# A change to a kernel

A Trainium2 kernel in raw Bass. Each change is traced through the code before it is run; then its result is given, and at the end why.

## The inputs

From the reference program:

~~~python
kernel_name = 'mk_xattn_ffn_d1_seqx_r4_8e1ab7'
~~~

The reference program's inputs, by name, type and shape:

~~~text
x: float32 [64, 256, 256]
ctx_1024: float32 [64, 120, 256]
L0_xattn_Wq: float32 [256, 256]
L0_xattn_bq: float32 [256]
L0_xattn_Wk: float32 [256, 256]
L0_xattn_bk: float32 [256]
L0_xattn_Wv: float32 [256, 256]
L0_xattn_bv: float32 [256]
L0_xattn_ln_gamma: float32 [256]
L0_xattn_ln_beta: float32 [256]
L0_ffn_gate_w: float32 [16, 256]
L0_ffn_expert_w: float32 [16, 256, 256]
L0_ffn_expert_b: float32 [16, 256]
~~~

## The kernel

This version passes the check below. Parts that the changes do not touch are left out, as marked.

~~~python
from contextlib import ExitStack
import concourse.bass as bass
from concourse import mybir
F32 = mybir.dt.float32
F32R = mybir.dt.float32r
BF16 = mybir.dt.bfloat16
I32 = mybir.dt.int32
U32 = mybir.dt.uint32
ALU = mybir.AluOpType
ACT = mybir.ActivationFunctionType
AX_X = mybir.AxisListType.X
P = 128
NB, S, D = 64, 256, 256
SC = 120
NH = 16
E = 16
NT = S // P
KC = D // P
TOK = NB * S
SCALE = (D // NH) ** -0.5
EPS = 1e-5
W0_COL, W1_COL, S_COL, ID_COL, POS_COL, RANK_COL, E0_COL, E1_COL = range(D, D + 8)
ROW = D + 8
FULL = D + ROW
# ... lines 25 to 28 left out
ROWS = SPARE + E * P
PAD_ID = TOK
OUT_ROWS = TOK + 2 * E * P
DUMP = TILES * P
LEAD, FILLS, FACTS = 12, 48, 8
V = 16
PAIRS = V // 2
# ... lines 36 to 42 stand in the diff
class Batch:
    def __init__(self, c):
        self.c = c
    def __sub__(self, n):
        return Batch(self.c - n)
    def __add__(self, n):
        return Batch(self.c + n)
    def exists(self):
        return 0 <= self.c < NB
    def times(self, k, plus=0):
# ... lines 53 to 57 left out
def settle(eng, passed):
    eng.sem_inc(passed, 1)
def dense_steps(step, low, high):
    for s in range(low, high):
        step(Batch(s))
def expert_bodies(eng, body, k, peel_first=0, peel_last=0):
    for i in range(peel_first):
        body(k, i)
    with eng.Fori(peel_first, TRIPS - peel_last) as i:
        body(k, i)
    for i in range(TRIPS - peel_last, TRIPS):
        body(k, i)
def pair_number(k, i, j):
    return i * PAIRS + (k * TRIPS * PAIRS + j)
def slot_uses(k, i, j, each, plus=0):
# ... lines 73 to 78 stand in the diff
        half = int(isinstance(i, int) and i * V >= P)
        row = (column * 2 + k) * 2 + half
        low = V - count if count > V // 2 else 0
        eng.load(regs[low:low + count], table[row:row + 1, bass.ds(i * V - half * P + low, count)])
        return [nc.snap(r, min_val=0, max_val=max_val) for r in regs[low:low + count]]
    return read
def build(nc, x, ctx_t, wkv_t, wq_t, gate_t, we_t, bkv, be, bq, gamma, beta, out):
    bins = [nc.dram_tensor("bins0", [ROWS, ROW], F32, kind="Internal").ap(),
            nc.dram_tensor("bins1", [DUMP + 2 * E * P, FULL], F32, kind="Internal").ap()]
# ... lines 88 to 90 left out
    with ExitStack() as ctx:
# ... lines 92 to 95 left out
        def sem(name):
            return ctx.enter_context(nc.semaphore(name))
        ident = sb("ident", [P, P])
        ones_row = sb("ones_row", [1, P])
        ones_bf = sb("ones_bf", [P, P], BF16)
        minus_ones = sb("minus_ones", [P, P])
        before = sb("before", [P, P], BF16)
        not_before = sb("not_before", [P, P], BF16)
        head_mask = sb("head_mask", [P, KC, P])
        iota_e = sb("iota_e", [P, E])
        id_step = sb("id_step", [P, NT], I32)
# ... lines 107 to 116 left out
        we_head = sb("we_head", [P, KC, E * D], F32R)
        we_rest = we[:].bitcast(F32R)
        we_sum = sb("we_sum", [P, 2, E * D // WE_PIECES])
        idle = sb("idle", [P, 2 * D], BF16)
# ... lines 121 to 158 left out
        cnt_i = sb("cnt_i", [P, 2, E], I32)
        tiles_i = sb("tiles_i", [P, 2, E], I32)
# ... lines 161 to 167 left out
        table = sb("table", [8, P], I32)
        base1 = sb("base1", [P, E])
        marks = sb("marks", [P, 2, 4, E])
        base_of = sb("base_of", [P, 4])
        row_in = sb("row_in", [P, V, FULL])
        row_flat = row_in[:].rearrange("p v r -> p (v r)")
        wkv = row_flat[:, 0:4 * D].rearrange("p (c n) -> p c n", c=KC)
        be_rows = row_flat[:, 4 * D:4 * D + E * D // 2].bitcast(BF16)
        put_at = sb("put_at", [P, V], I32)
        row_head = sb("row_head", [P, RB, 2, KC, P], F32R)
        row_rest = sb("row_rest", [P, RB, 2, KC, P], F32R)
        y = xh[:].rearrange("p a t d -> p (a t) d")[:, 0:V]
        ps_ht = ps("ps_ht", [P, KC, NT, P])
        ps_kv = ps("ps_kv", [P, 2 * D])
        ps_q = [ps(f"ps_q{n}", [P, 512]) for n in range(KC)]
        ps_mg = ps("ps_mg", [P, 512])
        ps_att = ps("ps_att", [P, NT, D])
        ps_h2t = ps("ps_h2t", [P, KC, NT, P])
        ps_rank = ps("ps_rank", [P, 512])
        ktv = ps_mg[:, 0:D]
        logits = ps_mg[:, D:D + NT * E].rearrange("p (t e) -> p t e", e=E)
        rank = ps_rank[:, 0:NT * 2 * E].rearrange("p (t c e) -> p t c e", t=NT, e=E)
        ps_rt = [ps_ht, ps_h2t] + [b[:].rearrange("p (t c n) -> p t c n", t=2, c=KC) for b in (ps_mg, ps_rank)]
        ps_y = [ps_att] + [b[:].rearrange("p (t d) -> p t d", t=2) for b in (ps_q[1], ps_kv, ps_q[0])]
        YB = len(ps_y)
        ps_fold = ps_ht[:].rearrange("p c t n -> p (c t n)")
        s_w = [sem(f"weights{n}_loaded") for n in range(4)]
        s_we = [sem(f"expert_weights_loaded{n}") for n in range(WE_PIECES)]
        s_whead = sem("weight_heads_ready")
        s_wrest = sem("weight_rests_ready")
        s_whalf = sem("weight_halves_added")
        s_wsum = sem("weight_column_sums_ready")
        s_fold = sem("weights_with_bias_ready")
        s_gsum = sem("gate_column_sums_ready")
# ... lines 202 to 205 left out
        s_passed = sem("passed_by_pool")
# ... lines 207 to 254 left out
        s_prk = sem("ranks_ready")
        s_pick = sem("rank_picked")
        s_pos = sem("positions_ready")
        s_end = sem("rank_ends_ready")
        s_tab = sem("table_step")
        s_found = sem("table_columns_ready")
# ... lines 261 to 266 stand in the diff
        s_py = sem("pair_multiplied")
        s_y = sem("pair_result_ready")
        s_loc = sem("second_position_step")
        s_part = [sem(f"partial_sums_loaded{n}") for n in range(PAIRS)]
        s_sum2 = sem("pair_rows_summed")
        s_put = [sem(f"pair_rows_put{n}") for n in range(PAIRS)]
# ... lines 273 to 277 left out
        def piece(n):
            return slice(n * E * D // WE_PIECES, (n + 1) * E * D // WE_PIECES)
        block = ctx.enter_context(nc.Block())
        @block.sync
        def _(sp):
            def load(b):
                n = b.buf(4)
                if b.c >= 4:
                    sp.wait_ge(s_xb, (b - 4).times(1, 1))
                    sp.wait_ge(s_h, (b - 4).times(1, 1))
                    sp.wait_ge(s_crest, (b - 4).times(1, 1))
                sp.dma_start(x_sb[:, n], batch_of(x_v, b)).then_inc(s_x[n], 16)
                sp.dma_start(c_sb[:, n], batch_of(ctx_t, b)).then_inc(s_c[n], 16)
            load(Batch(0))
            sp.dma_start(kv_bias[:], bkv.partition_broadcast(SC)).then_inc(s_w[1], 16)
            sp.dma_start(be_in[:], be.rearrange("(p n) -> p n", p=P)).then_inc(s_be_in, 16)
            sp.dma_start(wkv, wkv_t.rearrange("(c p) n -> p c n", p=P)).then_inc(s_w[0], 16)
            sp.dma_start(wq[:], wq_t.rearrange("(c p) n -> p c n", p=P)).then_inc(s_w[2], 16)
            sp.dma_start(bq_sb[:], bq).then_inc(s_w[2], 16)
            sp.dma_start(beta_sb[:], beta.partition_broadcast(P)).then_inc(s_w[3], 16)
            sp.dma_start(gamma_sb[:], gamma.partition_broadcast(P)).then_inc(s_w[3], 16)
            sp.dma_start(wg[:], gate_t.rearrange("(c p) n -> p c n", p=P)).then_inc(s_w[3], 16)
            load(Batch(1))
            load(Batch(2))
            sp.wait_ge(s_split, 5)
            sp.dma_start(parts_as_rows(be_dram), be_part[:]).then_inc(s_ebd, 16)
            load(Batch(3))
            sp.wait_ge(s_zero, 3)
            sp.wait_ge(s_ebd, 16)
            sp.dma_start(be_rows[0:65:32, :], be_dram).then_inc(s_eb, 16)
            def prepare_experts(step):
                for n in pieces(step, 4):
                    sp.dma_start(we[:, :, piece(n)],
                                 we_t.rearrange("(c p) n -> p c n", p=P)[:, :, piece(n)]
                                 ).then_inc(s_we[n], 16)
                if step >= LEAD - 4:
                    sp.wait_ge(s_const, 2)
                    q = step - (LEAD - 4)
                    spare = bins[0][SPARE + 4 * q * P:SPARE + 4 * (q + 1) * P, :].rearrange("(j p) d -> p j d", p=P)
                    sp.dma_start(spare[:, :, 0:D], zeros[:, 0:D].unsqueeze(1).to_broadcast([P, 4, D])
                                 ).then_inc(s_init, 16)
                    sp.dma_start(spare[:, :, D:ROW], pad_facts[:, 1, 4 * q:4 * q + 4, :]).then_inc(s_init, 16)
                if step == LEAD - 5:
                    sp.wait_ge(s_const, 2)
                    regions = bins[0][0:SPARE, :].rearrange("(r n) d -> n r d", n=REGION)
                    facts = pad_facts[:, 0].rearrange("p (r o) d -> p r o d", o=2)
                    for o, ends in enumerate((regions[0:PAD], regions[REGION - PAD:REGION])):
                        sp.dma_start(ends[:, :, 0:D], zeros[:, 0:D].unsqueeze(1).to_broadcast([P, E // 2, D])
                                     ).then_inc(s_init, 16)
                        sp.dma_start(ends[:, :, D:ROW], facts[:, :, o, :]).then_inc(s_init, 16)
            facts_of_all = pad_facts[:].rearrange("p a e d -> p (a e) d")
            def fill_second(n):
                j = n % FACTS
                rows1 = bins[1][n * FILL * P:(n + 1) * FILL * P, :].rearrange("(n p) d -> p n d", p=P)
                sp.dma_start(rows1[:, :, 0:2 * D], zeros[:].unsqueeze(1).to_broadcast([P, FILL, 2 * D])
                             ).then_inc(s_prefill, 16)
                sp.dma_start(rows1[:, :, 2 * D:FULL], facts_of_all[:, j * FILL:(j + 1) * FILL, :]
# ... lines 335 to 341 left out
                if LEAD <= s.c < LEAD + FILLS:
                    fill_second(s.c - LEAD)
            dense_steps(step, 0, NB)
            for n in range(4):
                sp.wait_ge(s_row[n], 32 * (NB // 4))
            sp.wait_ge(s_init, 2 * 16 * (E // 4 + 2))
# ... lines 348 to 377 stand in the diff
                        load_part(j, 0, FULL, s_in[j])
            expert_bodies(sp, load_first, 0, peel_first=1, peel_last=1)
            expert_bodies(sp, load_second, 1, peel_first=1)
            for j in range(PAIRS):
                sp.wait_ge(s_put[j], put_count(2, 0, j))
        @block.gpsimd
        def _(pool):
            steps = [0]
            def done(ins):
# ... lines 387 to 389 left out
            done(pool.memset(ident[:], 0.0))
            done(pool.affine_select(out=ident[:], in_=ident[:], compare_op=ALU.not_equal, fill=1.0, base=0,
                                    pattern=[[-1, P]], channel_multiplier=1))
            done(pool.memset(ones_bf[:], 1.0))
            done(pool.memset(ones_row[:], 1.0))
            done(pool.memset(minus_ones[:], -1.0))
            done(pool.affine_select(out=before[:], in_=ones_bf[:], compare_op=ALU.is_gt, fill=0.0, base=0,
                                    pattern=[[1, P]], channel_multiplier=-1))
            done(pool.affine_select(out=not_before[:], in_=ones_bf[:], compare_op=ALU.is_ge, fill=0.0, base=0,
# ... lines 399 to 401 left out
            done(pool.memset(head_mask[:], SCALE))
            done(pool.affine_select(out=mask, in_=mask, compare_op=ALU.is_ge, fill=0.0, base=0,
                                    pattern=[[0, KC], [-G, P // G], [0, G]], channel_multiplier=1))
            done(pool.affine_select(out=mask, in_=mask, compare_op=ALU.is_ge, fill=0.0, base=G - 1,
                                    pattern=[[0, KC], [G, P // G], [0, G]], channel_multiplier=-1))
            done(pool.iota(iota_e[:], [[1, E]], base=0, channel_multiplier=0,
                           allow_small_or_imprecise_dtypes=True))
            done(pool.iota(tile_no[:], [[P, 2]], base=0, channel_multiplier=1,
                           allow_small_or_imprecise_dtypes=True))
            done(pool.memset(bin_base[:], 0.0))
            base = bin_base[:].rearrange("p t c (r o) -> p t c r o", o=2)
            for t in range(NT):
                done(pool.iota(base[:, t, 0, :, 0], [[REGION, E // 2]], base=PAD, channel_multiplier=0,
# ... lines 415 to 424 left out
            def make_pads():
# ... lines 426 to 429 left out
                number = pad_facts[:].bitcast(I32)
# ... lines 431 to 433 left out
            def context_rest(b):
# ... lines 435 to 437 left out
                pool.tensor_tensor(c_rest[:, b.buf(2)], c_sb[:, b.buf(4)],
                                   c_head[:, b.buf(2)].bitcast(F32),
                                   ALU.subtract).then_inc(s_crest, 1)
            context_rest(Batch(0))
            def step(s):
# ... lines 443 to 447 left out
                if s.exists():
                    n = s.buf(2)
                    pool.wait_ge(s_x[s.buf(4)], s.uses(4, 16))
                    pool.tensor_tensor(x_beta[:, n], x_sb[:, s.buf(4)],
                                       beta_sb[:].unsqueeze(1).to_broadcast([P, NT, D]),
                                       ALU.add).then_inc(s_xb, 1)
                if s.c == 0:
                    make_pads()
                if s.c >= 1:
                    for n in pieces(s.c - 1, 1):
# ... lines 458 to 460 left out
                        pool.tensor_tensor(we_sum[:, n % 2], we[:, 0, piece(n)], we[:, 1, piece(n)],
                                           ALU.add).then_inc(s_whalf, 1)
                if s.c >= 4:
                    for n in pieces(s.c - 4, 1):
                        pool.wait_ge(s_whead, n + 1)
                        pool.tensor_tensor(we_rest[:, :, piece(n)], we[:, :, piece(n)],
                                           we_head[:, :, piece(n)].bitcast(F32),
                                           ALU.subtract).then_inc(s_wrest, 1)
                f = s - 3
                if f.exists():
                    r = rows[:, f.buf(4)]
                    if f.c >= 4:
                        pool.wait_ge(s_row[f.buf(4)], (f - 4).uses(4, 32))
                        ids = r[:, :, ID_COL].bitcast(I32)
                        pool.tensor_tensor(ids, ids, id_step[:], ALU.add).then_inc(s_id, 1)
                    pool.wait_ge(s_topi, f.times(1, 1))
                    pool.tensor_copy(r[:, :, E1_COL], top_i[:, f.buf(2), :, 1]).then_inc(s_e1, 1)
                    if f.c < NB - 1:
                        pool.wait_ge(s_w0, f.times(1, 1))
                        pool.tensor_tensor(r[:, :, W1_COL], r[:, :, W0_COL], exps[:, :, E + 1], ALU.mult).then_inc(s_w1, 1)
# ... lines 481 to 485 left out
                    for t in range(NT):
                        pool.indirect_dma_start(
                            out=bins[0], in_=r[:, t, :],
                            out_offset=bass.IndirectOffsetOnAxis(
                                ap=r[:, t, POS_COL:POS_COL + 1].bitcast(I32), axis=0),
                            in_offset=None).then_inc(s_row[f.buf(4)], 16)
            dense_steps(step, 0, NB + 3)
# ... lines 493 to 508 stand in the diff
            pe.matmul(ps_rank[:, 0:NT * 2 * E], ones_row[:], bin_base[0:1].rearrange("o t c e -> o (t c e)"),
                      start=True, stop=False, skip_group_check=True).then_inc(s_rank0, 1)
            def project_kv(s):
                pe.wait_ge(s_crest, s.times(1, 1))
                if s.c >= 1:
                    pe.wait_ge(s_kv, (s - 1).times(1, 1))
                elif s.c == 0:
                    pe.wait_ge(s_wkvr, 1)
                for c in range(KC):
                    head, rest = c_head[:, s.buf(2), c, :], c_rest[:, s.buf(2), c, :]
                    pe.matmul(ps_kv[0:SC, :], head, wkv_head[:, c, :], start=(c == 0), stop=False)
                    pe.matmul(ps_kv[0:SC, :], head, wkv_rest[:, c, :], start=False, stop=False)
                    mm = pe.matmul(ps_kv[0:SC, :], rest, wkv_head[:, c, :], start=False, stop=(c == KC - 1))
                mm.then_inc(s_pkv, 1)
            def attend(b):
# ... lines 524 to 527 left out
                for t in range(NT):
                    for c in range(KC):
                        mm = pe.matmul(ps_att[:, t, c * P:(c + 1) * P], q_t[:, c, t, :], kvm[:, c, :],
                                       start=True, stop=True)
                mm.then_inc(s_patt, 1)
            def transpose_h(b):
# ... lines 534 to 540 left out
                for c in range(KC):
                    for t in range(NT):
                        mm = pe.transpose(ps_ht[:, c, t, :], h[:, b.buf(4), t, c * P:(c + 1) * P], ident[:])
                mm.then_inc(s_pht, 1)
            def multiply_ktv(b):
# ... lines 546 to 548 left out
                for c in range(KC):
                    mm = pe.matmul(ktv[:, c * P:(c + 1) * P], kv[:, 0, c * P:(c + 1) * P],
                                   kv[:, 1, c * P:(c + 1) * P], start=True, stop=True)
                mm.then_inc(s_pm, 1)
            def project_q(b, dc):
# ... lines 554 to 559 left out
                for c in range(KC):
                    mm = pe.matmul(ps_q[dc][:, 0:S], wq[:, c, dc * P:(dc + 1) * P], h_t[:, c, :, :],
                                   start=(c == 0), stop=(c == KC - 1))
                mm.then_inc(s_pq, 1)
            def transpose_h2(b):
# ... lines 565 to 567 left out
                for c in range(KC):
                    for t in range(NT):
                        mm = pe.transpose(ps_h2t[:, c, t, :], rows[:, b.buf(4), t, c * P:(c + 1) * P], ident[:])
                mm.then_inc(s_ph2t, 1)
            def gate(b):
                pe.wait_ge(s_h2t, b.times(1, 1))
                pe.wait_ge(s_m, (b + 2).times(1, 1) if (b + 2).exists() else NB)
                if b.c >= NB - 2:
# ... lines 576 to 578 left out
                for t in range(NT):
                    for c in range(KC):
                        mm = pe.matmul(logits[:, t, :], h2_t[:, c, t, :], wg_centred[:, c, :],
                                       start=(c == 0), stop=(c == KC - 1))
                mm.then_inc(s_pg, 1)
# ... lines 584 to 586 left out
            def close_ranks(b):
                pe.wait_ge(s_pick, b.times(1, 1))
                counted(0, not_before, b, 0)
                counted(0, ones_bf, b, 1)
                return counted(1, not_before, b, 1)
            def rank_tokens(b):
# ... lines 593 to 596 left out
                counted(1, ones_bf, b, 0)
                counted(1, before, b, 1).then_inc(s_prk, 1)
            def sum_gate_columns(b):
                pe.wait_ge(s_w[3], 48)
                pe.wait_ge(s_ht, b.times(1, 1))
                for c in range(KC):
                    mm = pe.matmul(ps_fold[:, 0:E], minus_ones[:], wg[:, c, :], start=(c == 0), stop=(c == KC - 1))
                mm.then_inc(s_gsum, 1)
            def sum_columns(n, b):
                pe.wait_ge(s_whalf, n + 1)
                pe.wait_ge(s_ht, b.times(1, 1))
                if n == 0:
# ... lines 609 to 617 stand in the diff
                    project_q(s, 0)
                if (s - 3).exists():
# ... lines 620 to 625 stand in the diff
                if s.c == 1:
                    sum_gate_columns(s)
                if s.c >= 2:
                    for n in pieces(s.c - 2, 1):
                        sum_columns(n, s)
                if (s - 2).exists():
# ... lines 632 to 675 stand in the diff
            for k in range(2):
# ... lines 677 to 684 stand in the diff
            act.add_instruction(mybir.InstLoadActFuncSet(name=nc.get_next_instruction_name(),
                                                         act_func_set_id=LOG_EXP_SET, ins=[], outs=[]))
            act.wait_ge(s_zero, 1)
            def context_head(b):
                act.wait_ge(s_c[b.buf(4)], b.uses(4, 16))
                if b.c >= 2:
                    act.wait_ge(s_pkv, (b - 2).times(1, 1))
                act.activation(c_head[:, b.buf(2)], c_sb[:, b.buf(4)], ACT.Copy).then_inc(s_chead, 1)
            context_head(Batch(0))
            act.wait_ge(s_w[0], 16)
            act.activation(wkv_head[:], wkv, ACT.Copy).then_inc(s_wkvh, 1)
            def inverse_root(n, b):
                act.wait_ge(s_mv[n], b.times(1, 1))
                act.activation(lnv[:, n, :], st[:, n, b.buf(2), :, 2], ACT.Ln, bias=eps[:, 0:1],
                               scale=1.0 / D).then_inc(s_ln[n], 1)
                act.wait_ge(s_ln[n], b.times(1, 1))
                if n == 2:
                    act.activation(sigma[:], lnv[:, n, :], ACT.Exp, scale=0.5)
                act.activation(rstd[:, n, b.buf(2), :], lnv[:, n, :], ACT.Exp, scale=-0.5).then_inc(s_rstd[n], 1)
            def copy_q(b, dc):
# ... lines 705 to 709 left out
                act.activation(q_t[:, dc, :, :].rearrange("p t n -> p (t n)"), ps_q[dc][:, 0:S], ACT.Identity,
# ... lines 711 to 716 left out
            def shift_of_x1(b):
# ... lines 718 to 720 left out
                for t in range(NT):
                    a = act.activation(rows[:, b.buf(4), t, S_COL:S_COL + 1], st[:, 2, b.buf(2), t, 1:2], ACT.Identity,
# ... lines 723 to 739 left out
            def copy_h_t(b):
# ... lines 741 to 743 left out
                act.activation(h_t[:], ps_ht[:], ACT.Copy).then_inc(s_ht, 1)
            def copy_h2_t(b):
# ... lines 746 to 748 left out
                act.activation(h2_t[:], ps_h2t[:], ACT.Copy).then_inc(s_h2t, 1)
            def step(s):
# ... lines 751 to 773 left out
                for n in pieces(s.c - 3, 1):
                    act.wait_ge(s_fold, n + 1)
                    act.activation(we_head[:, :, piece(n)], we[:, :, piece(n)], ACT.Copy).then_inc(s_whead, 1)
            dense_steps(step, -1, NB + 3)
            def head_rows(k, i, j):
                number = pair_number(k, i, j)
                act.wait_ge(s_prt, number + 1)
# ... lines 781 to 803 stand in the diff
                    weigh(k, TRIPS - 1, j)
        @block.vector
        def _(dve):
            dve.memset(eps[:], EPS).then_inc(s_zero, 1)
            dve.memset(idle[:].bitcast(U32), 0).then_inc(s_zero, 1)
            dve.memset(be_rows.bitcast(U32), 0).then_inc(s_zero, 1)
            def split(src, rest, part, n):
                dve.tensor_copy(part[:, 0, :], src).then_inc(s_split, 1)
                dve.wait_ge(s_split, n + 1)
                dve.tensor_tensor(rest[:, 0, :], src, part[:, 0, :], ALU.subtract).then_inc(s_split, 1)
# ... lines 814 to 816 left out
                dve.tensor_tensor(rest[:, 1, :], rest[:, 0, :], part[:, 1, :], ALU.subtract).then_inc(s_split, 1)
# ... lines 818 to 822 left out
            def mean_shift(n, b):
                dve.wait_ge(s_rstd[n], b.times(1, 1))
                dve.scalar_tensor_tensor(out=nmr[:], in0=st[:, n, b.buf(2), :, 1], scalar=-1.0,
                                         in1=rstd[:, n, b.buf(2), :], op0=ALU.mult, op1=ALU.mult).then_inc(s_nmr[n], 1)
            def copy_scores(b):
# ... lines 828 to 830 left out
                dve.tensor_tensor(scores, logits, rstd[:, 2, b.buf(2), :].unsqueeze(2).to_broadcast([P, NT, E]),
                                  ALU.mult).then_inc(s_sc, 1)
# ... lines 833 to 836 left out
            def score_gaps(b):
                dve.wait_ge(s_top, b.times(1, 1))
                dve.tensor_tensor(gaps[:], scores_top[:, :, 0:E + 2], top[:, :, 0:1].to_broadcast([P, NT, E + 2]),
                                  ALU.subtract).then_inc(s_gap, 1)
# ... lines 841 to 846 left out
            def mark_experts(b):
                dve.wait_ge(s_topi, b.times(1, 1))
                dve.tensor_tensor(onehot[:, b.buf(2)], iota_e[:].unsqueeze(1).unsqueeze(1).to_broadcast([P, NT, 2, E]),
                                  top_i[:, b.buf(2), :, 0:2].unsqueeze(3).to_broadcast([P, NT, 2, E]),
                                  ALU.is_equal).then_inc(s_oh, 1)
            def sum_exps(b):
                dve.wait_ge(s_exp, b.times(1, 1))
                dve.tensor_reduce(sums[:], exps[:, :, 0:E], AX_X, ALU.add).then_inc(s_sums, 1)
# ... lines 855 to 857 left out
            def first_weights(b):
                dve.wait_ge(s_inv, b.times(1, 1))
                dve.tensor_tensor(rows[:, b.buf(4), :, W0_COL], inverse[:], rstd[:, 2, b.buf(2), :],
                                  ALU.mult).then_inc(s_w0, 1)
            def second_weights(b):
                dve.wait_ge(s_w0, b.times(1, 1))
                r = rows[:, b.buf(4)]
                dve.tensor_tensor(r[:, :, W1_COL], r[:, :, W0_COL], exps[:, :, E + 1], ALU.mult).then_inc(s_w1, 1)
            def pick_ranks(b):
                dve.wait_ge(s_prk, b.times(1, 1))
                dve.tensor_tensor(picked[:], rank.rearrange("p t c e -> p (t c) e"),
                                  onehot[:, b.buf(2)].rearrange("p t c e -> p (t c) e"),
                                  ALU.mult).then_inc(s_pick, 1)
# ... lines 871 to 878 left out
            def add_attention(b):
                dve.wait_ge(s_patt, b.times(1, 1))
                dve.wait_ge(s_h, b.times(1, 1))
                dve.tensor_tensor(att[:], ps_att[:], h[:, b.buf(4)], ALU.add).then_inc(s_att, 1)
            def add_kv_bias(b):
# ... lines 884 to 886 left out
                dve.tensor_tensor(kv[:].rearrange("p a d -> p (a d)"), ps_kv[0:SC, :], kv_bias[:],
                                  ALU.add).then_inc(s_kv, 1)
            def mask_ktv(b):
# ... lines 890 to 892 left out
                dve.tensor_tensor(kvm[:].rearrange("p c n -> p (c n)"), ktv,
                                  head_mask[:].rearrange("p c n -> p (c n)"), ALU.mult).then_inc(s_m, 1)
            def scale(b):
# ... lines 896 to 901 left out
            def finish_x1(b):
# ... lines 903 to 907 left out
                for t in range(NT):
                    dve.scalar_tensor_tensor(out=x1[:, b.buf(2), t, :], in0=scaled[:, t, :],
                                             scalar=rstd[:, 1, b.buf(2), t:t + 1],
                                             in1=x_beta[:, b.buf(2), t, :], op0=ALU.mult,
                                             op1=ALU.add).then_inc(s_x1, 1)
            def centre_gate():
                dve.wait_ge(s_gsum, 1)
                dve.scalar_tensor_tensor(out=wg_centred[:], in0=ps_fold[:, 0:E].unsqueeze(1).to_broadcast([P, KC, E]),
                                         scalar=1.0 / D, in1=wg[:], op0=ALU.mult, op1=ALU.add).then_inc(s_gfold, 1)
            def fold_bias(n):
                dve.wait_ge(s_wsum, n + 1)
                part = we[:, :, piece(n)]
                dve.scalar_tensor_tensor(out=part, in0=ps_fold.unsqueeze(1).to_broadcast([P, KC, 2 * D]),
                                         scalar=1.0 / D, in1=part, op0=ALU.mult, op1=ALU.add).then_inc(s_fold, 1)
            def step(s):
                p, b, f, nxt = s - 1, s - 2, s - 3, s + 1
                if s.c == 0:
                    dve.wait_ge(s_wkvh, 1)
                    dve.tensor_tensor(wkv_rest[:], wkv, wkv_head[:].bitcast(F32), ALU.subtract).then_inc(s_wkvr, 1)
# ... lines 927 to 982 left out
            def done(*ins):
# ... lines 984 to 989 left out
            done(dve.tensor_tensor(cnt_i[:], totals, base_less[:], ALU.subtract))
            done(dve.tensor_scalar(tiles_i[:], cnt_i[:], P.bit_length() - 1, None, ALU.logical_shift_right))
            done(dve.tensor_copy(tiles_f[:], tiles_i[:]), dve.tensor_copy(runs[:, 0], tiles_i[:]))
# ... lines 993 to 995 left out
            dve.tensor_scalar(sh[:, :, :, 1], ends[:, :, :, 1], -1.0, 1.0, ALU.mult, ALU.add)
            for k in range(2):
                dve.scalar_tensor_tensor(out=sh[:, k, :, 0], in0=tp[:, k, :, 0], scalar=-float(P),
                                         in1=ends[:, k, :, 0], op0=ALU.mult, op1=ALU.add)
            a, d = 0, 1
            while d < E:
                done(dve.tensor_tensor(runs[:, 1 - a], runs[:, a], scan[:, a, :, E // 2 - d:E // 2 + E - d], ALU.add))
                a, d = 1 - a, 2 * d
            upto, before_e = runs[:, a], runs[:, 1 - a]
            done(dve.tensor_scalar(shift[:, :, E], upto[:, :, E - 1], -float(P), float(SPARE), ALU.mult, ALU.add),
                 dve.tensor_tensor(before_e, upto, tiles_f[:], ALU.subtract))
            done(dve.scalar_tensor_tensor(out=shift[:, :, 0:E], in0=before_e, scalar=-float(P),
                                          in1=shift[:, :, 0:E], op0=ALU.mult, op1=ALU.add),
                 dve.tensor_tensor(reached[:], tile_no[:].unsqueeze(1).unsqueeze(3).to_broadcast([P, 2, 2, E]),
                                   upto.unsqueeze(2).to_broadcast([P, 2, 2, E]), ALU.is_ge))
            done(dve.tensor_tensor(delta[:], shift[:, :, 1:E + 1], shift[:, :, 0:E], ALU.subtract),
                 dve.tensor_reduce(found[:, 1], reached[:], AX_X, ALU.add))
            done(dve.tensor_tensor(reached_d[:], reached[:],
                                   delta[:].unsqueeze(2).to_broadcast([P, 2, 2, E]), ALU.mult))
            done(dve.tensor_reduce(found[:, 0], reached_d[:], AX_X, ALU.add))
            done(dve.tensor_tensor(found[:, 0], found[:, 0],
                                   shift[:, :, 0:1].to_broadcast([P, 2, 2]), ALU.add))
            dve.scalar_tensor_tensor(out=found[:, 0], in0=tile_no[:].unsqueeze(1).to_broadcast([P, 2, 2]),
                                     scalar=float(P), in1=found[:, 0], op0=ALU.mult, op1=ALU.add)
            dve.tensor_scalar(found[:, 1], found[:, 1], float(E - 1), float(D), ALU.min,
                              ALU.mult).then_inc(s_found, 1)
            done(dve.tensor_scalar(base1[:], before_e[:, 1], float(P), None, ALU.mult))
            dve.wait_ge(s_tt, 1)
            dve.tensor_copy(table[:], ps_kv[0:8, 0:P]).then_inc(s_table, 1)
            def rest_rows(k, i, j):
# ... lines 1026 to 1073 stand in the diff
                    sum_rows(k, TRIPS - 1, j)
def kernel(**inputs):
    import numpy as np
    import concourse.bacc as bacc
    from concourse.bass_utils import run_bass_kernel_spmd
    g = {n.replace("L0_xattn_", "").replace("L0_ffn_", ""): np.asarray(v) for n, v in inputs.items()}
    c = np.ascontiguousarray
    arrays = {
        "x": c(g["x"].reshape(TOK, D)),
        "ctx_t": c(g["ctx_1024"].transpose(0, 2, 1).reshape(NB, KC, P, SC).transpose(0, 2, 1, 3)),
# ... lines 1084 to 1099 left out
    return r.results[0]["out_rows"][0:TOK].reshape(NB, S, D)
~~~

## The check

Each version is built for the chip and then run in the instruction-level simulator with its race detector on. The run must end, and the outputs must be finite and agree with the reference within bounds. A version can fail by a data race, a semaphore race, a deadlock, NaN or inf, wrong values, a read of memory that it has not written, or a refusal by the build. The simulator fills memory that was never written with NaN and refuses most reads of bytes that still belong to an earlier tile.

## Change 1, to the kernel above

~~~diff
--- before.py
+++ after.py
@@ -36,7 +36,7 @@
 FILL = TILES // FILLS
 TRIPS = TILES // V
 FULL_TILES = TOK // P + E - 1
-WARM_TABLE, WARM_LOADS, WARM_BOUNDARY = 16, 20, 36
+WARM_ATTEND, WARM_H2, WARM_GATE, WARM_TABLE, WARM_LOADS, WARM_BOUNDARY, WARM_ROWS = 7, 4, 6, 17, 18, 36, 4
 WE_PIECES = 8
 RB = 4
 LOG_EXP_SET = 6
@@ -73,6 +73,8 @@
     return i * each + each * (k * TRIPS + j // PAIRS + plus)
 def put_count(k, i, j):
     return slot_uses(k, i, j, 32) - k * 16 * (TILES - FULL_TILES) * (j % PAIRS == PAIRS - 1)
+def first_trip(i):
+    return isinstance(i, int) and i == 0
 def table_reader(nc, eng, table, column, max_val):
     regs = [eng.alloc_register(f"column{column}_{n}") for n in range(V)]
     def read(k, i, count=V):
@@ -261,6 +263,14 @@
         s_tt = sem("table_transposed")
         s_table = sem("table_placed")
         s_in = [sem(f"row_pair_loaded{n}") for n in range(PAIRS)]
+        s_in0 = sem("first_row_tile_loaded")
+        s_prt0 = sem("first_row_tile_transposed")
+        s_rhead0 = sem("first_row_tile_head_ready")
+        s_rt0 = sem("first_row_tile_copied")
+        s_py0 = sem("first_tile_multiplied")
+        s_y0 = sem("first_tile_result_ready")
+        s_loc0 = sem("first_second_position_step")
+        s_sum0 = sem("first_tile_rows_summed")
         s_prt = sem("row_pair_transposed")
         s_rhead = sem("row_heads_ready")
         s_rt = sem("row_pair_copied")
@@ -348,30 +358,29 @@
             sp.wait_ge(s_table, 1)
             first_rows = table_reader(nc, sp, table, 0, ROWS - P)
             def load_first(k, i):
-                first_trip = isinstance(i, int) and i == 0
-                firsts = first_rows(k, i, V // 4 if first_trip else V)
+                firsts = first_rows(k, i, V // 4 if first_trip(i) else V)
                 for j in range(PAIRS):
-                    if not first_trip:
+                    if not first_trip(i):
                         sp.wait_ge(s_put[j], put_count(k, i, j))
                     elif 2 * j == V // 4:
                         firsts += first_rows(k, i, V - V // 4)
                     for t in range(2):
-                        sp.dma_start(row_in[:, 2 * j + t, D:FULL],
-                                     bins[k][bass.ds(firsts[2 * j + t], P), :]).then_inc(s_in[j], 16)
+                        sp.dma_start(row_in[:, 2 * j + t, D:FULL], bins[k][bass.ds(firsts[2 * j + t], P), :]
+                                     ).then_inc(s_in0 if first_trip(i) and j + t == 0 else s_in[j], 16)
             def load_second(k, i):
                 def load_part(j, low, high, landed):
                     for t in range(2 * j, 2 * j + 2):
-                        sp.dma_start(row_in[:, t, low:high],
-                                     bins[k][bass.ds(i * (V * P) + t * P, P), low:high]).then_inc(landed, 16)
+                        first = first_trip(i) and t == 0 and landed is s_in[0]
+                        sp.dma_start(row_in[:, t, low:high], bins[k][bass.ds(i * (V * P) + t * P, P), low:high]
+                                     ).then_inc(s_in0 if first else landed, 16)
                 if isinstance(i, int) and i == 0:
                     for j in range(PAIRS):
                         sp.wait_ge(s_put[j], put_count(1, 0, j))
-                    for half in range(2):
-                        pairs = range(half * PAIRS // 2, (half + 1) * PAIRS // 2)
-                        for j in pairs:
-                            load_part(j, D, FULL, s_in[j])
-                        for j in pairs:
-                            load_part(j, 0, D, s_part[j])
+                    load_part(0, D, FULL, s_in[0])
+                    for j in range(1, PAIRS):
+                        load_part(j, D, FULL, s_in[j])
+                        load_part(j - 1, 0, D, s_part[j - 1])
+                    load_part(PAIRS - 1, 0, D, s_part[PAIRS - 1])
                 else:
                     for j in range(PAIRS):
                         sp.wait_ge(s_sum2, pair_number(k, i, j) - PAIRS + 1)
@@ -493,16 +502,21 @@
             pool.wait_ge(s_prefill, 2 * 16 * FILLS)
             def put(k, i):
                 for j in range(PAIRS):
-                    pool.wait_ge(s_sum2, pair_number(k, i, j) + 1)
-                    settle(pool, s_passed)
+                    first = first_trip(i) and j == 0
+                    if not first:
+                        pool.wait_ge(s_sum2, pair_number(k, i, j) + 1)
+                        settle(pool, s_passed)
                     last = isinstance(i, int) and i == TRIPS - 1
                     for t in range(2 * j, min(2 * j + 2, FULL_TILES - i * V) if last else 2 * j + 2):
+                        if first:
+                            pool.wait_ge(s_sum2 if t else s_sum0, pair_number(k, i, j) + 1 if t else k + 1)
+                            settle(pool, s_passed)
                         pool.indirect_dma_start(
                             out=bins[1] if k == 0 else out, in_=row_in[:, t, :] if k == 0 else y[:, t, :],
                             out_offset=bass.IndirectOffsetOnAxis(ap=put_at[:, t:t + 1], axis=0),
                             in_offset=None).then_inc(s_put[j], 16)
-            expert_bodies(pool, put, 0, peel_last=1)
-            expert_bodies(pool, put, 1, peel_last=1)
+            expert_bodies(pool, put, 0, peel_first=1, peel_last=1)
+            expert_bodies(pool, put, 1, peel_first=1, peel_last=1)
         @block.tensor
         def _(pe):
             pe.wait_ge(s_const, 1)
@@ -609,9 +623,15 @@
                     pe.wait_ge(s_eb, 16)
                 pe.matmul(ps_fold, ones_bf[:], be_rows[:, piece(n)], start=True, stop=False)
                 pe.matmul(ps_fold, minus_ones[:], we_sum[:, n % 2], start=False, stop=True).then_inc(s_wsum, 1)
+            def keep_warm(bank, times):
+                for _ in range(times):
+                    pe.matmul(bank[:, 0:2 * D], ones_bf[:], idle[:], start=True, stop=True)
             def step(s):
+                draining = s.c >= NB
                 if (s - 1).exists():
                     attend(s - 1)
+                if draining:
+                    keep_warm(ps_kv, WARM_ATTEND if s.c == NB else WARM_GATE)
                 if s.exists():
                     transpose_h(s)
                     project_kv(s)
@@ -620,6 +640,8 @@
                     rank_tokens(s - 3)
                 if (s - 2).exists():
                     transpose_h2(s - 2)
+                    if draining:
+                        keep_warm(ps_kv, WARM_H2)
                 if s.exists():
                     multiply_ktv(s)
                     project_q(s, 1)
@@ -632,44 +654,58 @@
                     gate(s - 2)
             dense_steps(step, 0, NB + 3)
             close_ranks(Batch(NB - 1)).then_inc(s_end, 1)
-            def keep_warm(bank, times):
-                for _ in range(times):
-                    pe.matmul(bank[:, 0:2 * D], ones_bf[:], idle[:], start=True, stop=True)
             keep_warm(ps_q[0], WARM_TABLE)
             pe.wait_ge(s_found, 1)
             pe.transpose(ps_kv[0:8, 0:P], found[:].rearrange("p q c h -> p (q c h)"), ident[:]).then_inc(s_tt, 1)
             keep_warm(ps_q[0], WARM_LOADS)
+            def transpose_tile(j, t):
+                for c in range(KC):
+                    at = D + c * P
+                    mm = pe.transpose(ps_rt[j % RB][:, t, c, :],
+                                      row_in[:, 2 * (j % PAIRS) + t, at:at + P], ident[:])
+                return mm
+            def loads(k, i, j):
+                return slot_uses(k, i, j, 32, 1) - 16 * (k + 1) * (j % PAIRS == 0)
             def transpose_rows(k, i, j):
-                pe.wait_ge(s_in[j % PAIRS], slot_uses(k, i, j, 32, 1))
-                for t in range(2):
-                    for c in range(KC):
-                        at = D + c * P
-                        mm = pe.transpose(ps_rt[j % RB][:, t, c, :],
-                                          row_in[:, 2 * (j % PAIRS) + t, at:at + P], ident[:])
-                mm.then_inc(s_prt, 1)
+                pe.wait_ge(s_in[j % PAIRS], loads(k, i, j))
+                transpose_tile(j, 0)
+                transpose_tile(j, 1).then_inc(s_prt, 1)
             pe.wait_ge(s_table, 1)
             offsets = table_reader(nc, pe, table, 1, (E - 1) * D)
+            def products_tile(j, t, at):
+                o = ps_y[j % YB][:, t, :]
+                for c in range(KC):
+                    heads, rests = row_head[:, j % RB, t, c, :], row_rest[:, j % RB, t, c, :]
+                    w_head = we_head[:, c, bass.ds(at[2 * j + t], D)]
+                    pe.matmul(o, heads, w_head, start=(c == 0), stop=False)
+                    pe.matmul(o, rests, w_head, start=False, stop=False)
+                    mm = pe.matmul(o, heads, we_rest[:, c, bass.ds(at[2 * j + t], D)], start=False,
+                                   stop=(c == KC - 1))
+                return mm
             def products(k, i, j, at):
-                number = pair_number(k, i, j)
-                pe.wait_ge(s_rt, number + 1)
-                for t in range(2):
-                    o = ps_y[j % YB][:, t, :]
-                    for c in range(KC):
-                        heads, rests = row_head[:, j % RB, t, c, :], row_rest[:, j % RB, t, c, :]
-                        w_head = we_head[:, c, bass.ds(at[2 * j + t], D)]
-                        pe.matmul(o, heads, w_head, start=(c == 0), stop=False)
-                        pe.matmul(o, rests, w_head, start=False, stop=False)
-                        mm = pe.matmul(o, heads, we_rest[:, c, bass.ds(at[2 * j + t], D)], start=False,
-                                       stop=(c == KC - 1))
-                mm.then_inc(s_py, 1)
+                pe.wait_ge(s_rt, pair_number(k, i, j) + 1)
+                products_tile(j, 0, at)
+                products_tile(j, 1, at).then_inc(s_py, 1)
+            def first_pair(k, at, bank):
+                pe.wait_ge(s_in0, 16 * (k + 1))
+                transpose_tile(0, 0).then_inc(s_prt0, 1)
+                pe.wait_ge(s_in[0], loads(k, 0, 0))
+                transpose_tile(0, 1).then_inc(s_prt, 1)
+                keep_warm(bank, WARM_ROWS)
+                pe.wait_ge(s_rt0, k + 1)
+                products_tile(0, 0, at).then_inc(s_py0, 1)
+                transpose_rows(k, 0, 1)
+                pe.wait_ge(s_rt, pair_number(k, 0, 0) + 1)
+                products_tile(0, 1, at).then_inc(s_py, 1)
             def multiply(k, i):
-                at = first_at if isinstance(i, int) and i == 0 else offsets(k, i)
+                at = first_at if first_trip(i) else offsets(k, i)
                 for j in range(PAIRS):
-                    starting = isinstance(i, int) and i == 0 and j < 2
+                    starting = first_trip(i) and j < 2
                     ending = isinstance(i, int) and i == TRIPS - 1 and j >= PAIRS - 2
                     if not starting and not ending:
                         transpose_rows(k, i, j + 2)
-                    products(k, i, j, at)
+                    if not (first_trip(i) and j == 0):
+                        products(k, i, j, at)
                     if starting:
                         transpose_rows(k, i, j + 2)
             pe.wait_ge(s_wrest, WE_PIECES)
@@ -677,8 +713,7 @@
                 if k == 1:
                     keep_warm(ps_rank, WARM_BOUNDARY)
                 first_at = offsets(k, 0)
-                for j in range(2):
-                    transpose_rows(k, 0, j)
+                first_pair(k, first_at, (ps_q[0], ps_rank)[k])
                 expert_bodies(pe, multiply, k, peel_first=1, peel_last=1)
         @block.scalar
         def _(act):
@@ -781,23 +816,35 @@
                 if not (isinstance(number, int) and number < RB):
                     act.wait_ge(s_py, number + 1 - RB)
                 act.activation(row_head[:, j % RB], ps_rt[j % RB][:], ACT.Copy).then_inc(s_rhead, 1)
+            def weigh_tile(k, j, t):
+                out_of, w = ps_y[j % YB][:, t, :], D + (W0_COL, W1_COL)[k]
+                return act.activation(out_of, out_of, ACT.Relu, scale=row_in[:, 2 * (j % PAIRS) + t, w:w + 1])
             def weigh(k, i, j):
-                number = pair_number(k, i, j)
+                act.wait_ge(s_py, pair_number(k, i, j) + 1)
+                weigh_tile(k, j, 0)
+                weigh_tile(k, j, 1).then_inc(s_y, 1)
+            def first_pairs(k):
+                number = pair_number(k, 0, 0)
+                act.wait_ge(s_prt0, k + 1)
+                if k == 1:
+                    act.wait_ge(s_py, number + 1 - RB)
+                act.activation(row_head[:, 0, 0], ps_rt[0][:, 0], ACT.Copy).then_inc(s_rhead0, 1)
+                act.wait_ge(s_prt, number + 1)
+                act.activation(row_head[:, 0, 1], ps_rt[0][:, 1], ACT.Copy).then_inc(s_rhead, 1)
+                act.wait_ge(s_py0, k + 1)
+                weigh_tile(k, 0, 0).then_inc(s_y0, 1)
+                head_rows(k, 0, 1)
                 act.wait_ge(s_py, number + 1)
-                out_of = ps_y[j % YB]
-                j = j % PAIRS
-                for t in range(2):
-                    w = D + (W0_COL, W1_COL)[k]
-                    a = act.activation(out_of[:, t, :], out_of[:, t, :], ACT.Relu, scale=row_in[:, 2 * j + t, w:w + 1])
-                a.then_inc(s_y, 1)
+                weigh_tile(k, 0, 1).then_inc(s_y, 1)
+                head_rows(k, 0, 2)
+                weigh(k, 0, 1)
+                head_rows(k, 0, 3)
             def choice(k, i):
-                for j in range(PAIRS):
-                    starting = isinstance(i, int) and i == 0 and j < 4
-                    if starting and j >= 2:
-                        weigh(k, i, j - 2)
+                if first_trip(i):
+                    first_pairs(k)
+                for j in range(4 if first_trip(i) else 0, PAIRS):
                     head_rows(k, i, j)
-                    if not starting:
-                        weigh(k, i, j - 2)
+                    weigh(k, i, j - 2)
             for k in range(2):
                 expert_bodies(act, choice, k, peel_first=2)
                 for j in range(PAIRS - 2, PAIRS):
@@ -1026,48 +1073,78 @@
                 dve.wait_ge(s_rhead, pair_number(k, i, j) + 1)
                 dve.tensor_tensor(row_rest[:, j % RB], ps_rt[j % RB][:], row_head[:, j % RB].bitcast(F32),
                                   ALU.subtract).then_inc(s_rt, 1)
-            def locate(i, j):
-                tiles = slice(2 * j, 2 * j + 4)
-                at = i * (3 * PAIRS // 2) + 3 * j // 2
+            def locate(tiles, done, at):
+                many = tiles.stop - tiles.start
                 facts = row_in[:, tiles, D:FULL]
-                dve.tensor_tensor(marks[:, 0], iota_e[:].unsqueeze(1).to_broadcast([P, 4, E]),
-                                  facts[:, :, E1_COL:E1_COL + 1].to_broadcast([P, 4, E]), ALU.is_equal).then_inc(s_loc, 1)
-                dve.wait_ge(s_loc, at + 1)
-                dve.tensor_tensor(marks[:, 1], marks[:, 0], base1[:].unsqueeze(1).to_broadcast([P, 4, E]),
-                                  ALU.mult).then_inc(s_loc, 1)
-                dve.wait_ge(s_loc, at + 2)
-                dve.tensor_reduce(base_of[:], marks[:, 1], AX_X, ALU.add).then_inc(s_loc, 1)
-                dve.wait_ge(s_loc, at + 3)
-                dve.tensor_tensor(put_at[:, tiles], base_of[:], facts[:, :, RANK_COL].bitcast(I32), ALU.add)
+                here, worth = marks[:, 0, 0:many], marks[:, 1, 0:many]
+                dve.tensor_tensor(here, iota_e[:].unsqueeze(1).to_broadcast([P, many, E]),
+                                  facts[:, :, E1_COL:E1_COL + 1].to_broadcast([P, many, E]), ALU.is_equal).then_inc(done, 1)
+                dve.wait_ge(done, at + 1)
+                dve.tensor_tensor(worth, here, base1[:].unsqueeze(1).to_broadcast([P, many, E]),
+                                  ALU.mult).then_inc(done, 1)
+                dve.wait_ge(done, at + 2)
+                dve.tensor_reduce(base_of[:, 0:many], worth, AX_X, ALU.add).then_inc(done, 1)
+                dve.wait_ge(done, at + 3)
+                dve.tensor_tensor(put_at[:, tiles], base_of[:, 0:many], facts[:, :, RANK_COL].bitcast(I32), ALU.add)
+            def sum_tile(k, j, t):
+                slot = 2 * (j % PAIRS) + t
+                return dve.scalar_tensor_tensor(out=row_in[:, slot, 0:D], in0=row_in[:, slot, D:2 * D],
+                                                scalar=row_in[:, slot, D + S_COL:D + S_COL + 1],
+                                                in1=ps_y[j % YB][:, t, :], op0=ALU.subtract, op1=ALU.add)
+            def place_pair(j):
+                pair = slice(2 * j, 2 * j + 2)
+                dve.tensor_copy(put_at[:, pair], row_in[:, pair, D + ID_COL].bitcast(I32))
             def sum_rows(k, i, j):
                 number = pair_number(k, i, j)
                 dve.wait_ge(s_y, number + 1)
-                if k == 1:
+                if k == 0:
+                    sum_tile(k, j, 0)
+                    at = sum_tile(k, j, 1)
+                else:
                     dve.wait_ge(s_part[j % PAIRS], 32)
                     if not (isinstance(number, int) and number < (TRIPS + 1) * PAIRS):
                         dve.wait_ge(s_put[j % PAIRS], put_count(k, i, j))
-                out_of = ps_y[j % YB]
-                j = j % PAIRS
-                pair = slice(2 * j, 2 * j + 2)
-                if k == 0:
-                    for n, t in enumerate(range(2 * j, 2 * j + 2)):
-                        at = dve.scalar_tensor_tensor(out=row_in[:, t, 0:D], in0=row_in[:, t, D:2 * D],
-                                                      scalar=row_in[:, t, D + S_COL:D + S_COL + 1],
-                                                      in1=out_of[:, n, :], op0=ALU.subtract, op1=ALU.add)
-                else:
-                    dve.tensor_copy(put_at[:, pair], row_in[:, pair, D + ID_COL].bitcast(I32))
+                    out_of = ps_y[j % YB]
+                    j = j % PAIRS
+                    pair = slice(2 * j, 2 * j + 2)
+                    place_pair(j)
                     at = dve.tensor_tensor(y[:, pair], out_of[:], row_in[:, pair, 0:D], ALU.add)
                 at.then_inc(s_sum2, 1)
+            def first_pairs(k):
+                number = pair_number(k, 0, 0)
+                def sum_one(t):
+                    if k == 0:
+                        return sum_tile(k, 0, t)
+                    return dve.tensor_tensor(y[:, t], ps_y[0][:, t, :], row_in[:, t, 0:D], ALU.add)
+                for t, (headed, rested, count) in enumerate(((s_rhead0, s_rt0, k + 1), (s_rhead, s_rt, number + 1))):
+                    dve.wait_ge(headed, count)
+                    dve.tensor_tensor(row_rest[:, 0, t], ps_rt[0][:, t], row_head[:, 0, t].bitcast(F32),
+                                      ALU.subtract).then_inc(rested, 1)
+                if k == 0:
+                    locate(slice(0, 2), s_loc0, 0)
+                else:
+                    dve.wait_ge(s_part[0], 32)
+                    place_pair(0)
+                dve.wait_ge(s_y0, k + 1)
+                sum_one(0).then_inc(s_sum0, 1)
+                rest_rows(k, 0, 1)
+                dve.wait_ge(s_y, number + 1)
+                sum_one(1).then_inc(s_sum2, 1)
+                if k == 0:
+                    locate(slice(2, 4), s_loc0, 3)
+                rest_rows(k, 0, 2)
+                sum_rows(k, 0, 1)
+                rest_rows(k, 0, 3)
+                if k == 0:
+                    locate(slice(4, 8), s_loc, 0)
             def choice(k, i):
-                for j in range(PAIRS):
-                    starting = isinstance(i, int) and i == 0 and j < 4
-                    if starting and j >= 2:
-                        sum_rows(k, i, j - 2)
+                if first_trip(i):
+                    first_pairs(k)
+                for j in range(4 if first_trip(i) else 0, PAIRS):
                     rest_rows(k, i, j)
                     if k == 0 and j % 2 == 1:
-                        locate(i, j - 1)
-                    if not starting:
-                        sum_rows(k, i, j - 2)
+                        locate(slice(2 * j - 2, 2 * j + 2), s_loc, i * (3 * PAIRS // 2) + 3 * (j // 2) - 3)
+                    sum_rows(k, i, j - 2)
             for k in range(2):
                 expert_bodies(dve, choice, k, peel_first=1)
                 for j in range(PAIRS - 2, PAIRS):
~~~

### Trace

1. Hunks in order.
- Constants: WARM counts. New `first_trip(i)`. Eight new semaphores.
- SP: tile 0 of trip 0 signals `s_in0` instead of `s_in[0]`, and `load_second` reorders its part loads.
- Pool: `put` is peeled, and pair 0 goes tile by tile on `s_sum0` and `s_sum2`.
- PE dense part: `keep_warm(ps_kv, ...)` for steps from NB on.
- PE expert part: `transpose_tile`, `loads`, `products_tile`, `first_pair`. Pair 0 is split by tile over `ps_rt[0]` (`ps_ht`) and `ps_y[0]` (`ps_att`).
- ACT: `weigh_tile`, `first_pairs`.
- DVE: `locate` with a width and a semaphore, `sum_tile`, `place_pair`, `first_pairs`.

2. Load counts. At k=0, trip 0, `s_in0` gets 16 and `s_in[0]` gets 16 from tile 1. `loads(0,0,0)` = 32 - 16 = 16. At i=1, j=0 it is 64 - 16 = 48, and 16 + 32 have been posted. For k=1, `loads(1,0,0)` = 32(TRIPS+1) - 32; posted are 32·TRIPS - 16 plus 16, the same. `s_in0` reaches 32, matching `16 * (k + 1)`. In `load_second`, `landed is s_in[0]` keeps the part load of tile 0 on `s_part[0]`. The next `s_in[0]` load waits for `s_put[0]`, which lies behind the use of tile 1, so the counts cannot be met by another trip's DMA.

3. Could the reordered part loads overwrite rows still being put? All eight `s_put` waits come before the first load of `load_second`, so no. Each `s_part[j]` still receives 32.

4. `locate` counts. Trip 0: `s_loc0` at 0 waits for 1, 2, 3, and at 3 waits for 4, 5, 6. `locate(slice(4, 8), s_loc, 0)` leaves `s_loc` at 3. j=5 gives 3·2 - 3 = 3 and j=7 gives 6, leaving 9. Trip 1, j=1: 12 + 0 - 3 = 9; j=3: 12. Later trips add 12 each. Widths 2, 2 and 4 fit `marks` and `base_of`. Tiles 2 and 3 are read after `rest_rows(k, 0, 1)`, so they have landed.

5. Is `put_at` written before each put? Columns 0 and 1 are written before `sum_one(0).then_inc(s_sum0, 1)`, columns 2 and 3 before `sum_rows(k, 0, 1)`, and 4 to 7 before the loop. For k=1, `place_pair(0)` follows `dve.wait_ge(s_part[0], 32)`, which follows all k=0 puts. Pool waits `s_sum0` for k+1, then `s_sum2` for number+1; DVE posts both. `s_put[0]` still gets 32 in trip 0.

6. Deadlock check, trip 0. PE: transpose 0a, 0b, warm, `s_rt0`, product 0a, transpose 1, product 0b, transpose 2, product 1, transpose 3, transpose 4, product 2. ACT: head 0a, 0b, weigh 0a, head 1, weigh 0b, head 2, weigh 1, head 3, head 4, weigh 2. DVE: rest 0a, 0b, sum 0a, rest 1, sum 0b, rest 2, sum 1, rest 3. Product 1 waits `s_rt` 2 from rest 1, which needs head 1 and sum 0a; both precede it. Weigh 1 comes after head 2, whose transpose 2 comes before product 1. No cycle exists. `s_rt`, `s_py` and `s_y` each count one for pair 0.

7. Draining warmers. At s=NB they write `ps_kv`. Was its last reader, `add_kv_bias(NB-1)`, finished? `attend(NB-1)` uses `kvm`, which comes from `ktv` made out of `kv`. The waits in `attend` and `multiply_ktv` are left out; the data chain supports this. Later steps have no reader of `ps_kv` until `table`, and the transpose into it follows in PE order. The `ps_q[0]` and `ps_rank` warmers in `first_pair` touch banks already warmed just before with nobody reading them.

8. Reuse of `ps_y` banks. Product 4 writes `ps_att` after `s_rt` 5; rest 4 follows all of DVE's `first_pairs`, so both sums of pair 0 are done. For k=1, `row_head[:, 0]` waits `s_py` number+1-RB, the product of the pair four earlier. This closes.

9. Now the split inside one bank. `ps_ht` is `[P, KC, NT, P]` fp32: 2·2·128·4 = 2048 bytes per partition, one whole bank. `ps_rt[0][:, 0]` and `ps_rt[0][:, 1]` are its two halves. PE runs

`transpose_tile(0, 0).then_inc(s_prt0, 1)`
`pe.wait_ge(s_in[0], loads(k, 0, 0))`
`transpose_tile(0, 1).then_inc(s_prt, 1)`

ACT, after `act.wait_ge(s_prt0, k + 1)`, runs `act.activation(row_head[:, 0, 0], ps_rt[0][:, 0], ACT.Copy)`. Does anything make PE wait for that read before transpose 0b? The only wait between is on the DMA of tile 1, and `s_rhead0` is waited for by DVE alone. The PE write and the ACT read share a bank and all quadrants, unordered. The Trainium skill's page "PSUM — Partial Sum Buffer" says that two engines at once on one bank and quadrant raise a collision even at disjoint columns, reads against reads included.

10. Is it alone? DVE, after `s_rhead0`, reads `ps_rt[0][:, 0]` while ACT, after `s_prt`, reads `ps_rt[0][:, 1]`; nothing orders these two either. It can also meet transpose 0b if tile 1 lands late. Similarly `ps_att` is 2·256·4 = 2048 bytes. After `s_py0`, ACT rewrites tile 0 with Relu, and after `s_y0` DVE reads it in `sum_one(0)`. PE goes on to `products_tile(0, 1, at)` after transpose 1 and `s_rt`; it waits for neither `s_y0` nor `s_sum0`. ACT's `weigh_tile(k, 0, 1)` likewise waits only for `s_py`, not for `s_sum0`.

11. Did the earlier code permit this? Before, the whole pair passed PE to ACT to DVE through `s_prt`, `s_rhead`, `s_py` and `s_y`, one engine per bank at a time. `gate` waits for `s_m` of b+2 although `logits` and `ktv` occupy disjoint columns of `ps_mg`, which is bank exclusion. The split drops that discipline for pair 0 in both passes. Byte ranges themselves stay disjoint, so a detector that looked only at bytes would be silent; values would then be right.

12. Weighing. Counters, table addresses, puts and the wait graph hold. The fault met first is the access to `ps_ht` in `first_pair(0, ...)`: transpose 0b against ACT's read of tile 0, followed by the ACT/DVE pair and the `ps_att` accesses. The missing ordering is certain; an overlap in time depends on when tile 1 lands, which is likely close behind tile 0. The forecast is a PSUM bank conflict, with some doubt about how strictly it is reported.

Verdict before the run: it fails with a data race (chance of passing: 27 in 100).

### Result

The version failed with a data race.

~~~text
PsumBankConflict: PSUM bank conflict (core 0): Activation READ(ps_ht) and the earlier PE WRITE(ps_ht) both use PSUM bank 0, partitions 0-31, and nothing orders them: the earlier instruction is PE instruction #2262 and engine Activation is only synchronized with PE instructions through #2260.
Prior Instruction I-6577 :  PE Matmult out=[dt.float32@ps_ht_set+384:[[512, 128], [1, 128]]] in=[dt.float32@ident_set:[[128, 128], [1, 128]], dt.float32@row_in_set+904:[[8320, 128], [1, 128]]] start_tensor_calc=True stop_tensor_calc=True is_transpose=True tile_size=(128, 128) tile_position=(0, 0)  update:S[row_pair_transposed]++1
Current Instruction I-11768 : ACT Activation wait:S[first_row_tile_transposed]>=1 out=[dt.float32r@row_head_set:[[2048, 128], [1, 256]]] in=[dt.float32@ps_ht_set:[[512, 128], [1, 256]], 0, 1, 0] func=ActivationFunctionType.Copy  update:S[first_row_tile_head_ready]++1
~~~

## Trying a fix

Steps 9 and 10 found this: `I-6577` is transpose 0b, PE #2262; `I-11768` is ACT's tile 0 head copy, ordered only through #2260. Tile 0 needs its own transpose and product banks; waits would surrender the split. Ring entry 3 is free until pair 3.

~~~diff
--- before.py
+++ after.py
@@ -659,8 +659,8 @@
             pe.transpose(ps_kv[0:8, 0:P], found[:].rearrange("p q c h -> p (q c h)"), ident[:]).then_inc(s_tt, 1)
             keep_warm(ps_q[0], WARM_LOADS)
-            def transpose_tile(j, t):
+            def transpose_tile(j, t, off=0):
                 for c in range(KC):
                     at = D + c * P
-                    mm = pe.transpose(ps_rt[j % RB][:, t, c, :],
+                    mm = pe.transpose(ps_rt[(j + off) % RB][:, t, c, :],
                                       row_in[:, 2 * (j % PAIRS) + t, at:at + P], ident[:])
                 return mm
@@ -673,6 +673,6 @@
             pe.wait_ge(s_table, 1)
             offsets = table_reader(nc, pe, table, 1, (E - 1) * D)
-            def products_tile(j, t, at):
-                o = ps_y[j % YB][:, t, :]
+            def products_tile(j, t, at, off=0):
+                o = ps_y[(j + off) % YB][:, t, :]
                 for c in range(KC):
                     heads, rests = row_head[:, j % RB, t, c, :], row_rest[:, j % RB, t, c, :]
@@ -689,10 +689,10 @@
             def first_pair(k, at, bank):
                 pe.wait_ge(s_in0, 16 * (k + 1))
-                transpose_tile(0, 0).then_inc(s_prt0, 1)
+                transpose_tile(0, 0, -1).then_inc(s_prt0, 1)
                 pe.wait_ge(s_in[0], loads(k, 0, 0))
                 transpose_tile(0, 1).then_inc(s_prt, 1)
                 keep_warm(bank, WARM_ROWS)
                 pe.wait_ge(s_rt0, k + 1)
-                products_tile(0, 0, at).then_inc(s_py0, 1)
+                products_tile(0, 0, at, -1).then_inc(s_py0, 1)
                 transpose_rows(k, 0, 1)
                 pe.wait_ge(s_rt, pair_number(k, 0, 0) + 1)
@@ -714,5 +714,5 @@
                     keep_warm(ps_rank, WARM_BOUNDARY)
                 first_at = offsets(k, 0)
-                first_pair(k, first_at, (ps_q[0], ps_rank)[k])
+                first_pair(k, first_at, ps_q[0])
                 expert_bodies(pe, multiply, k, peel_first=1, peel_last=1)
         @block.scalar
@@ -817,6 +817,6 @@
                     act.wait_ge(s_py, number + 1 - RB)
                 act.activation(row_head[:, j % RB], ps_rt[j % RB][:], ACT.Copy).then_inc(s_rhead, 1)
-            def weigh_tile(k, j, t):
-                out_of, w = ps_y[j % YB][:, t, :], D + (W0_COL, W1_COL)[k]
+            def weigh_tile(k, j, t, off=0):
+                out_of, w = ps_y[(j + off) % YB][:, t, :], D + (W0_COL, W1_COL)[k]
                 return act.activation(out_of, out_of, ACT.Relu, scale=row_in[:, 2 * (j % PAIRS) + t, w:w + 1])
             def weigh(k, i, j):
@@ -829,9 +829,9 @@
                 if k == 1:
                     act.wait_ge(s_py, number + 1 - RB)
-                act.activation(row_head[:, 0, 0], ps_rt[0][:, 0], ACT.Copy).then_inc(s_rhead0, 1)
+                act.activation(row_head[:, 0, 0], ps_rt[-1][:, 0], ACT.Copy).then_inc(s_rhead0, 1)
                 act.wait_ge(s_prt, number + 1)
                 act.activation(row_head[:, 0, 1], ps_rt[0][:, 1], ACT.Copy).then_inc(s_rhead, 1)
                 act.wait_ge(s_py0, k + 1)
-                weigh_tile(k, 0, 0).then_inc(s_y0, 1)
+                weigh_tile(k, 0, 0, -1).then_inc(s_y0, 1)
                 head_rows(k, 0, 1)
                 act.wait_ge(s_py, number + 1)
@@ -1087,9 +1087,9 @@
                 dve.wait_ge(done, at + 3)
                 dve.tensor_tensor(put_at[:, tiles], base_of[:, 0:many], facts[:, :, RANK_COL].bitcast(I32), ALU.add)
-            def sum_tile(k, j, t):
+            def sum_tile(k, j, t, off=0):
                 slot = 2 * (j % PAIRS) + t
                 return dve.scalar_tensor_tensor(out=row_in[:, slot, 0:D], in0=row_in[:, slot, D:2 * D],
                                                 scalar=row_in[:, slot, D + S_COL:D + S_COL + 1],
-                                                in1=ps_y[j % YB][:, t, :], op0=ALU.subtract, op1=ALU.add)
+                                                in1=ps_y[(j + off) % YB][:, t, :], op0=ALU.subtract, op1=ALU.add)
             def place_pair(j):
                 pair = slice(2 * j, 2 * j + 2)
@@ -1115,9 +1115,9 @@
                 def sum_one(t):
                     if k == 0:
-                        return sum_tile(k, 0, t)
-                    return dve.tensor_tensor(y[:, t], ps_y[0][:, t, :], row_in[:, t, 0:D], ALU.add)
+                        return sum_tile(k, 0, t, t - 1)
+                    return dve.tensor_tensor(y[:, t], ps_y[t - 1][:, t, :], row_in[:, t, 0:D], ALU.add)
                 for t, (headed, rested, count) in enumerate(((s_rhead0, s_rt0, k + 1), (s_rhead, s_rt, number + 1))):
                     dve.wait_ge(headed, count)
-                    dve.tensor_tensor(row_rest[:, 0, t], ps_rt[0][:, t], row_head[:, 0, t].bitcast(F32),
+                    dve.tensor_tensor(row_rest[:, 0, t], ps_rt[t - 1][:, t], row_head[:, 0, t].bitcast(F32),
                                       ALU.subtract).then_inc(rested, 1)
                 if k == 0:
~~~

Tile 0 uses `ps_rank` and `ps_q[0]`, tile 1 `ps_ht` and `ps_att`, so the overlapping engines touch different banks. Pair 3 reuses the borrowed banks after `s_rt0` and `s_rt`. For k=1 the warmers move to `ps_q[0]`; the loads behind all `s_put` waits order them after its old readers. Counts are unchanged. The remaining risk is a hidden second fault in the new semaphores or a left-out reader of `ps_rank`; a pass is more likely. Chance of passing: 83 in 100.

The patched version passed the check.

The pass confirms that separate banks for tile 0, at both handoffs, satisfy the race detector; the patched version was not run on a chip. The patch cures the fault and adds no wait. It keeps the per-tile order and gives up only `ps_rank` as the bank of the second pass's `WARM_ROWS` warmer, which would now overwrite tile 0's transpose there. "waits would surrender the split" is too strong: with waits, tile 0 could still start before tile 1 has landed, and what would be lost is the overlap of two engines' work on the two tiles. Waits were not tried. The transpose and product halves were not tested apart.

## Why change 1 failed

The deciding rule is on the Trainium skill's page about PSUM: engines are kept apart by bank and quadrant, not by address. Before the change, `s_prt`, `s_rhead`, `s_py` and `s_y` each stood for a whole pair, so one engine at a time held each bank.

A run on the chip would be harmed whenever the accesses overlap: the page reports an error status and wrong reads. That overlap is not run here.

The trace in hindsight. The forecast was right. Step 9 decided it: "The only wait between is on the DMA of tile 1", with both halves in one 2048-byte bank. The recounts of steps 2, 4 and 6 hold: `s_in[0]` 16 then 48, `s_loc` 3, 6, 9, 12, and the engine order without a cycle. Step 2 names `s_put[0]` as the wait before the next `s_in[0]` load. In the second pass, after trip 0, that wait is `sp.wait_ge(s_sum2, pair_number(k, i, j) - PAIRS + 1)` instead; it too lies behind the use of tile 1, so the conclusion stands.

Step 7 rested partly on the left-out waits of `attend` and `multiply_ktv`. The patched version leaves the draining warmers as they were and passes.

Step 12's doubt about "how strictly it is reported" is settled: the checker objects to missing order even on disjoint columns. The further conflicts of step 10, DVE against ACT and PE on `ps_ht` and all three engines on `ps_att`, were not reported separately. They follow from the code, and the patched version lacks them because tile 0 is transposed into `ps_rank` and multiplied into `ps_q[0]`.

To carry over. When a handoff between engines is split from a pair to single tiles, check whether both tiles lie in one PSUM bank and quadrant. If they do, a semaphore per tile does not suffice: every access to the bank by one engine must be ordered against the accesses by the other engines, reads against reads included, or the tiles need separate banks or quadrants.
